# A change to a kernel

A Trainium2 kernel in raw Bass. Each change is traced through the code before it is run; then its result is given, and at the end why.

## The inputs

From the reference program:

~~~python
kernel_name = 'mk_seq_postln_d1_jaxref_r4_d93ed7'
~~~

The reference program's inputs, by name, type and shape:

~~~text
L0_attn_x: float32 [2, 2048, 256]
L0_attn_w_dw: float32 [256, 3]
L0_attn_w_pw: float32 [256, 256]
L0_attn_w_qkv: float32 [768, 256]
L0_attn_w_o: float32 [256, 256]
L0_attn_w_gate: float32 [256, 256]
L0_attn_b_gate: float32 [256]
L0_attn_ln_g: float32 [256]
L0_attn_ln_b: float32 [256]
L0_attn_w_moe_gate: float32 [4, 256]
L0_attn_w1: float32 [4, 1024, 256]
L0_attn_b1: float32 [4, 1024]
L0_attn_w2: float32 [4, 256, 1024]
L0_attn_b2: float32 [4, 256]
L0_ffn_W_router: float32 [256, 8]
L0_ffn_b_router: float32 [8]
L0_ffn_W1: float32 [8, 256, 1024]
L0_ffn_b1: float32 [8, 1024]
L0_ffn_W2: float32 [8, 1024, 256]
L0_ffn_b2: float32 [8, 256]
~~~

## The kernel

This version passes the check below. Parts that the changes do not touch are left out, as marked.

~~~python
from contextlib import ExitStack
import numpy as np
import concourse.bass as bass
from concourse import mybir
ALU = mybir.AluOpType
ACT = mybir.ActivationFunctionType
AX = mybir.AxisListType
F32 = mybir.dt.float32
F16 = mybir.dt.float16
U32 = mybir.dt.uint32
I32 = mybir.dt.int32
P = 128
B, T, D = 2, 2048, 256
NTOK = B * T
KD = D // P
CH = P
NCH = NTOK // CH
BLK = 512
CPB = BLK // CH
NBLK = NTOK // BLK
BPB = T // BLK
H, DH = 16, 16
NP = 4 * H * DH
HE = DH + 1
E1, FF = 4, 1024
FC = FF // P
E2 = 8
W1C, W2C = KD * FF, FC * D
WC = W1C + W2C
TILE = 256
CAP = NTOK + 2 * TILE
LEAST = 2 * NTOK // TILE
MOST = LEAST + E2
SCALE = 256.0
INV = 1.0 / SCALE
NR = 8
NG = NCH // NR
EPS = 1e-5
PW, QKV, WO, WG, MG, RT = 0, 512, 2048, 2560, 3072, 3080
SMALL = 3096
# ... lines 41 to 45 left out
T_DVE = ["kS", "keep", "mask0", "mask1", "mask2", "mask3", "den", "rden", "attn", "kvt",
         "kvadd", "alo", "g2", "x3", "bn", "aggr", "h0", "hlo", "gmax", "ngmax", "rsum", "gw"]
T_ACT = ["qS", "qT", "ahi", "hhi", "gexp"]
T_PE = ["phit", "score", "av", "kv", "at", "wo", "ht", "lg"]
T_POOL = ["clear", "xres", "veps", "rstd", "hg", "hb"]
R_DVE = ["bn", "aggr", "x5", "xlo", "lg", "top", "dlt", "topi", "m1", "m2", "m12", "rank", "p1", "p2",
         "cnt", "idx", "pos"]
# ... lines 53 to 58 stand in the diff
        def sb(name, shape, dt=F32):
            return ctx.enter_context(nc.sbuf_tensor(name, shape, dt))
        def ps(name):
            return ctx.enter_context(nc.psum_tensor(name, [P, 512], F32))
        def sem(name):
            return ctx.enter_context(nc.semaphore(name))
        xg = nc.dram_tensor("expert_rows", [E2 * CAP, D], F32, kind="Internal")
        yg = nc.dram_tensor("expert_out", [(MOST + E2) * TILE, D], F32, kind="Internal")
        stage = sb("stage", [P, 2, W1C])
        small_hi, small_lo = sb("small_hi", [P, SMALL], F16), sb("small_lo", [P, SMALL], F16)
        w_hi, w_lo = sb("w_hi", [P, E1, WC], F16), sb("w_lo", [P, E1, WC], F16)
        wdw_s = sb("wdw_s", [P, KD * 3])
        rows_s = sb("rows_s", [P, 3 * D + E2])
# ... lines 72 to 81 left out
        MO = {}
        o = 0
        for name, n in (("ident", P), ("causal", P), ("block", H // 2 * HE), ("even", 1), ("odd", 1),
                        ("keep", NCH + 1), ("new", NCH + 1), ("iota8", E2), ("base", E2)):
            MO[name] = masks_s[:, o:o + n]
            o += n
        ident, causal = MO["ident"], MO["causal"]
# ... lines 89 to 95 stand in the diff
        xTb = sb("xTb", [P, 2, KD, BLK + 2])
        yT = sb("yT", [P, KD, CH])
        y_hi, y_lo = sb("y_hi", [P, KD, CH], F16), sb("y_lo", [P, KD, CH], F16)
        x2T = sb("x2T", [P, KD, CH + 1])
        x2_hi, x2_lo = sb("x2_hi", [P, KD, CH], F16), sb("x2_lo", [P, KD, CH], F16)
        dT, d_hi, d_lo = yT, y_hi, y_lo
        vext = sb("vext", [P, H, HE])
        x2tok = sb("x2tok", [P, D])
        gz, gt = sb("gz", [P, D]), sb("gt", [P, D])
        r1, r2, rq = sb("r1", [P, 2 * D]), sb("r2", [P, 2 * D]), sb("rq", [P, 2 * D])
        phm, phe = r1, r2
        phi = sb("phi", [P, 2 * D])
        qTs = r2[:, D:2 * D].rearrange("p (k n) -> p k n", k=KD)
        sm = sb("sm", [P, 4, 4, CH])
        parts = sm[:, :, :, :].rearrange("p a b n -> p (a b n)").bitcast(F16)
        qp, kp = (parts[:, n * NP:(n + 1) * NP].rearrange("p (h c d) -> p h c d", c=4, d=DH) for n in range(2))
        qS, kS = (parts[:, n * NP:(n + 1) * NP].rearrange("p (g n) -> p g n", n=CH) for n in (2, 3))
# ... lines 113 to 122 stand in the diff
        acc = sb("acc", [P, 2, CPB, D])
        s32 = sb("s32", [P, 2, BLK])
        h_hi, h_lo = sb("h_hi", [P, 4, BLK], F16), sb("h_lo", [P, 4, BLK], F16)
        pbn, pmv, prstd = sb("pbn", [P, 6]), sb("pmv", [P, 2]), sb("prstd", [P, 1])
        px_hi, px_lo = sb("px_hi", [P, KD, CH], F16), sb("px_lo", [P, KD, CH], F16)
        plg = sb("plg", [P, E2])
        top8 = sb("top8", [P, 8])
        topi = sb("topi", [P, 8], U32)
        m1, m2, m12 = sb("m1", [P, E2]), sb("m2", [P, E2]), sb("m12", [P, E2], F16)
        rank = sb("rank", [P, E2])
        count = sb("count", [P, E2])
        junk = sb("junk", [P, 2, E2])
        posf, pos = sb("posf", [P, 2]), sb("pos", [P, NCH, 2])
        idx, idx8 = sb("idx", [P, 2], U32), sb("idx8", [P, NR, 2], U32)
        cf, ci, ct = sb("cf", [P, E2]), sb("ci", [P, E2], I32), sb("ct", [P, E2], I32)
# ... lines 138 to 143 stand in the diff
        u_hi, u_lo = (t[:, :, :].rearrange("p a (b n) -> p (a b) n", n=TILE) for t in (h_hi, h_lo))
        shift = junk[:, 0, :]
        move, moved = (g2[:, n * 2 * NCH:(n + 1) * 2 * NCH].rearrange("p (c a) -> p c a", a=2) for n in range(2))
        posy = g2[:, 4 * NCH:6 * NCH].rearrange("p (c a) -> p c a", a=2).bitcast(U32)
        dlt, wexp, wone = sb("dlt", [P, NCH]), *(kvt[:, 1, n * NCH:(n + 1) * NCH] for n in range(2))
        wt = sb("wt", [P, 2, NCH])
        rows8 = w_hi[:, :, :].rearrange("p e c -> p (e c)").bitcast(F32)[:, 0:NR * 2 * D]\
            .rearrange("p (r n d) -> p r n d", r=NR, n=2)
        fin = w_lo[:, :, :].rearrange("p e c -> p (e c)").bitcast(F32)[:, 0:2 * NR * D]\
# ... lines 153 to 159 stand in the diff
        U = [A[1], A[2], A[3], Hb[0]]
        l_const, l_x, l_xT = sem("l_const"), sem("l_x"), sem("l_xT")
        l_stage = [sem(f"l_stage{i}") for i in range(2)]
        whi_done = sem("whi_done")
        passed = sem("passed")
        stage_used = sem("stage_used")
        small_split = sem("small_split")
        wch = sem("wch")
        w_ready = sem("w_ready")
        cst = sem("cst")
        b2_act, b2_dve = sem("b2_act"), sem("b2_dve")
        fdve, fact, fpe = sem("fdve"), sem("fact"), sem("fpe")
        tdve, tact, tpe, tpool = sem("tdve"), sem("tact"), sem("tpe"), sem("tpool")
# ... lines 173 to 178 stand in the diff
        u1_done, relu_done, uhi_done, ulo_done, u2_done, y_done, y_out = (
            sem(n) for n in ("u1_done", "relu_done", "uhi_done", "ulo_done", "u2_done", "y_done", "y_out"))
        wexp_done = sem("wexp_done")
        l_y = [sem(f"l_y{i}") for i in range(NR)]
        sum_done, stat_done, feps, frstd, normed = (
            sem(n) for n in ("sum_done", "stat_done", "feps", "frstd", "normed"))
        idx8_done, fin_out = sem("idx8_done"), [sem(f"fin_out{n}") for n in range(2)]
        def at(steps, q, name):
# ... lines 187 to 192 stand in the diff
                    wait(s, at(steps, q - 1, name)) if wait else eng.wait_ge(s, at(steps, q - 1, name))
        def pairs(ap):
            return ap.rearrange("p (g two) -> p g two", two=2)
        def cols(w, off, n):
            return w[:, off:off + KD * n].rearrange("p (k n) -> p k n", k=KD)
        block = ctx.enter_context(nc.Block())
        @block.sync
        def _(sp):
            for dst, src in ((masks_s[:, :], masks), (wdw_s[:, :], wdw), (rows_s[:, :], rows.partition_broadcast(P)),
                             (b1_s[:, :], moe1_b), (b1r_s[:, :], moe2_b), (b2_f, b2rows),
                             (rope_s[:, :, :, :], rope)):
                sp.dma_start(dst, src).then_inc(l_const, 16)
# ... lines 205 to 219 left out
            for n in range(2 * E1):
                sp.wait_ge(stage_used, n + 1)
                sp.dma_start(stage[:, n % 2, :], moe1[:, n * W1C:(n + 1) * W1C]).then_inc(l_stage[n % 2], 16)
                if n < NBLK - 1:
                    load_x(n + 1)
            sp.wait_ge(cst, 4)
            for e in range(E2):
                sp.dma_start(xg[e * CAP:e * CAP + TILE, :].rearrange("(s p) d -> p s d", p=P),
                             zeros[:, :].unsqueeze(1).broadcast_to([P, TILE // P, D])).then_inc(z_done, 16)
            for n in range(2):
                sp.wait_ge(stage_used, 2 * E1 + n + 1)
                sp.dma_start(stage[:, n % 2, :], moe2[0, :, n * W1C:(n + 1) * W1C]).then_inc(l_stage[n % 2], 16)
# ... lines 232 to 259 stand in the diff
                sp.wait_ge(normed, (i + 1) * NR)
                sp.dma_start(out[i * NR * P:(i + 1) * NR * P, :].rearrange("(r p) d -> p r d", p=P), fin[:, i % 2, :, :])\
                  .then_inc(fin_out[i % 2], 16)
            for n in range(2):
                sp.wait_ge(fin_out[n], 16 * (NG // 2))
        @block.tensor
        def _(pe):
            pe.sem_inc(rpe, len(R_PE))
            pe.sem_inc(xt_done, 1)
            pe.sem_inc(u2_done, 1)
            mm = nc.tensor.matmul
            def three(outp, wl, xl, first=True, last=True):
                n = len(wl[0])
                for k in range(n):
                    for i, (a, b) in enumerate(((0, 0), (0, 1), (1, 0))):
                        ins = mm(outp, wl[a][k], xl[b][k], start=first and k == 0 and i == 0,
                                 stop=last and k == n - 1 and i == 2, skip_group_check=True)
                return ins
            def ks(t, off=0, n=None):
                return [t[:, k, off:off + n] if n else t[:, k, :] for k in range(KD)]
            def front_pw(q):
                pe.wait_ge(fdve, at(F_DVE, q, "ylo"))
                before_chunk(pe, q, (tdve, T_DVE, "kvt"))
                for eh in range(KD):
                    ins = three(A[1][:, eh * P:(eh + 1) * P],
# ... lines 285 to 287 left out
            def front_qkv(q):
# ... lines 289 to 297 left out
                for k in range(KD):
                    ins = nc.tensor.transpose(A[0][:, D + k * P:D + (k + 1) * P], x2T[:, k, 1:CH + 1], ident)
                ins.then_inc(fpe, 1)
            def phit(q):
# ... lines 302 to 307 left out
                for n in range(KD):
                    ins = nc.tensor.transpose(A[3][:, n * P:(n + 1) * P], phi[:, n * P:(n + 1) * P], ident)
                ins.then_inc(tpe, 1)
            def score(q):
                pe.wait_ge(tact, at(T_ACT, q, "qT"))
                pe.wait_ge(tdve, at(T_DVE, q, "kS"))
                for h in range(H):
                    bank, o, r = (h % 2) * 2 + h // 8, (h % 8) // 2 * CH, (h % 2) * 64
                    ins = mm(A[bank][:, o:o + CH], kS[r:r + 3 * DH, h // 2, :], qS[r:r + 3 * DH, h // 2, :],
                             start=True, stop=True, skip_group_check=True)
                ins.then_inc(tpe, 1)
            def av(q, between):
                pe.wait_ge(tdve, at(T_DVE, q, "mask3"))
                for half in range(KD):
# ... lines 322 to 324 left out
                    for h8 in range(H // 2):
                        if between and h8 in (1, 4, 7):
                            next(between)
                        ins = mm(A[0][:, o + h8 * HE:o + (h8 + 1) * HE], sm[:, (h8 % 2) * 2 + half, h8 // 2, :],
                                 vext[:, half * H // 2 + h8, :], start=False, stop=True, skip_group_check=True)
                ins.then_inc(tpe, 1)
                for half in range(KD):
                    ins = mm(A[1][:, half * H // 2 * HE:(half + 1) * H // 2 * HE], phi[:, D + half * P:D + (half + 1) * P],
                             vext[:, half * H // 2:(half + 1) * H // 2, :], start=True, stop=True, skip_group_check=True)
                ins.then_inc(tpe, 1)
            def at_(q):
                pe.wait_ge(tdve, at(T_DVE, q, "attn"))
                for k in range(KD):
                    ins = nc.tensor.transpose(A[2][:, k * P:(k + 1) * P], attn[:, k * P:(k + 1) * P], ident)
# ... lines 339 to 343 left out
            def ht(q):
                pe.wait_ge(tpool, at(T_POOL, q, "hb"))
                for k in range(KD):
                    ins = nc.tensor.transpose(A[3][:, D + k * P:D + (k + 1) * P], h0[:, k * P:(k + 1) * P], ident)
                ins.then_inc(tpe, 1)
            def lg(q, b, j):
# ... lines 350 to 353 left out
            def g1(b, n, i):
# ... lines 355 to 364 left out
                for k in range(KD):
                    for m, (a, x_) in enumerate(((0, 0), (0, 1), (1, 0))):
                        ins = mm(Hb[n % 2][:, :], ws[a][k], xs[x_][k], start=k == 0 and m == 0,
# ... lines 368 to 371 left out
            def g2_(n, i):
# ... lines 373 to 382 left out
                for t in range(CPB):
                    w = [t2[:, e, W1C + c * D:W1C + (c + 1) * D] for t2 in (w_hi, w_lo)]
                    ins = three(Yb[t // 2][:, (t % 2) * D:(t % 2 + 1) * D],
# ... lines 386 to 388 left out
            def post_xt(p):
                pe.wait_ge(rdve, at(R_DVE, p, "x5"))
                for k in range(KD):
                    ins = nc.tensor.transpose(A[0][:, k * P:(k + 1) * P], px5[:, k * P:(k + 1) * P], ident)
# ... lines 393 to 402 left out
            def step(b, i, j, ffn=True, att=True, post=True):
                q = (i + 1) * CPB + j
                p = (i - 1) * CPB + j
                for c in range(FC):
                    if att:
                        if c == 0: phit(q)
                        if c == 1: score(q)
                        if c == 2: av(q, g1(b, j * FC + c, i) if ffn else None)
                        if c == 3: at_(q); front_pw(q + 1)
                    if post:
                        if c == 3: post_xt(p)
                        if c == 4: post_rl(p)
                        if c == 5: post_rk(p)
                    if att:
                        if c == 5: front_qkv(q + 1)
                    if ffn and not (att and c == 2):
                        for _ in g1(b, j * FC + c, i):
                            pass
                    if att:
                        if c == 3: wo(q)
                        if c == 5: ht(q)
                        if c == 6: lg(q, b + 1, j)
                    if ffn:
                        n = j * FC + c - 2
                        if n >= 0:
                            g2_(n, i)
                        elif not (isinstance(i, int) and i == 0):
                            g2_(n + E1 * FC, i - 1)
            pe.wait_ge(small_split, 4)
            pe.wait_ge(cst, 9)
# ... lines 433 to 439 left out
            with pe.Fori(0, (NBLK - 2) // 2) as i:
                for b in (1, 2):
                    for j in range(CPB):
                        step(b, 2 * i + b, j)
            pe.wait_ge(fact, at(F_ACT, NCH, "gt"))
            for j in range(CPB):
# ... lines 446 to 453 stand in the diff
                    pe.wait_ge(xtlo_done, g)
                for s in range(2):
                    for k in range(KD):
                        ins = nc.tensor.transpose(A[0][:, k * TILE + s * P:k * TILE + (s + 1) * P],
                                                  xin[:, s, k * P:(k + 1) * P], ident)
                ins.then_inc(xt_done, 1)
            transposes(0)
            with pe.Fori(0, E2 // 2) as ep:
                for s in range(2):
# ... lines 463 to 466 left out
                    pe.sem_inc(passed, 1)
                    with pe.Fori(0, nt) as t:
# ... lines 469 to 471 left out
                        for n in range(FC + 4):
# ... lines 473 to 480 left out
                            if n >= 4:
# ... lines 482 to 490 left out
                                for r in range(2):
                                    ins = three(Yb[0][:, r * D:(r + 1) * D],
                                                [[u_hi[:, c, r * P:(r + 1) * P]], [u_lo[:, c, r * P:(r + 1) * P]]], w,
                                                first=False, last=c == FC - 1)
                        ins.then_inc(u2_done, 1)
        @block.vector
        def _(dve):
# ... lines 498 to 501 left out
            def split_lo(out_, in_, hi, scale=1.0):
                return V.scalar_tensor_tensor(out=out_, in0=in_, scalar=scale, in1=hi, op0=ALU.mult, op1=ALU.subtract)
            def front_conv(q, b, j, i):
                xt = xTb[:, b % 2]
# ... lines 506 to 519 left out
            def front_x2(q, b, j):
                xt = xTb[:, b % 2]
# ... lines 522 to 570 left out
            def tail_mask(q):
                dve.wait_ge(tpe, at(T_PE, q, "score"))
                for j in range(4):
                    V.tensor_tensor(sm[:, j, :, :], A[j][:, :].rearrange("p (m n) -> p m n", m=4),
                                    causal.unsqueeze(1).broadcast_to([P, 4, CH]), ALU.mult).then_inc(tdve, 1)
            def tail_attn(q):
                o = A[0][:, 0:H * HE].rearrange("p (h e) -> p h e", e=HE)
                dve.wait_ge(tpe, at(T_PE, q, "av"))
                V.tensor_scalar(den[:, :].unsqueeze(2), o[:, :, DH:HE], 1e-6, None, ALU.add).then_inc(tdve, 1)
                dve.wait_ge(tdve, at(T_DVE, q, "den"))
                V.reciprocal(rden[:, :], den[:, :]).then_inc(tdve, 1)
                dve.wait_ge(tdve, at(T_DVE, q, "rden"))
                V.tensor_tensor(attn[:, :].rearrange("p (h d) -> p h d", d=DH), o[:, :, 0:DH],
                                rden[:, :].unsqueeze(2).broadcast_to([P, H, DH]), ALU.mult).then_inc(tdve, 1)
                dve.wait_ge(tpe, at(T_PE, q, "kv"))
                V.tensor_tensor(kvt[:, :, :], A[1][:, 0:H * HE].rearrange("p (k n) -> p k n", k=KD),
                                MO["block"].unsqueeze(1).broadcast_to([P, KD, H // 2 * HE]), ALU.mult).then_inc(tdve, 1)
                dve.wait_ge(tdve, at(T_DVE, q, "kvt"))
# ... lines 589 to 595 stand in the diff
                dve.sem_inc(passed, 1)
                V.bn_aggr(mv_[:, :], bn_[:, :]).then_inc(sem_, 1)
            def tail_x3(q):
                dve.wait_ge(tpe, at(T_PE, q, "wo"))
                V.scalar_tensor_tensor(out=g2[:, :], in0=gt[:, :], scalar=1.0, in1=A[3][:, 0:D],
                                       op0=ALU.add, op1=ALU.mult).then_inc(tdve, 1)
                dve.wait_ge(tdve, at(T_DVE, q, "g2"))
                V.scalar_tensor_tensor(out=x3[:, :], in0=g2[:, :], scalar=0.5 * INV, in1=x2tok[:, :],
                                       op0=ALU.mult, op1=ALU.add).then_inc(tdve, 1)
                dve.wait_ge(tdve, at(T_DVE, q, "x3"))
                norm(tdve, T_DVE, q, bn, mv, x3[:, :], ("bn",))
            def tail_h0(q):
                dve.wait_ge(tpool, at(T_POOL, q, "rstd"))
                V.tensor_scalar(h0[:, :], x3[:, :], mv[:, 0:1], rstd[:, 0:1], ALU.subtract, ALU.mult).then_inc(tdve, 1)
# ... lines 610 to 666 left out
                V.tensor_scalar(m1[:, :], MO["iota8"], topi[:, 0:1], None, ALU.is_equal).then_inc(rdve, 1)
                V.tensor_scalar(m2[:, :], MO["iota8"], topi[:, 1:2], None, ALU.is_equal).then_inc(rdve, 1)
# ... lines 669 to 681 left out
            def step(b, i, j, ffn=True, att=True, post=True, w_split=False):
# ... lines 683 to 685 left out
                for c in range(FC):
# ... lines 687 to 728 left out
                            front_conv(q + 2, b + 1 + (j >= CPB - 2), (j + 2) % CPB, i + 1 + (j >= CPB - 2))
                        if c == 7: tail_gate(q, b + 1, j)
                    if w_split:
                        if c == 1: split_half_lo(2 * j)
                        if c == 4: split_half_lo(2 * j + 1)
                    if ffn and c not in (0, 3, FC - 1):
                        hlo(j * FC + c, i)
# ... lines 736 to 742 stand in the diff
            V.memset(parts, 0.0).then_inc(cst, 1)
            dve.wait_ge(l_const, 16 * 7)
            V.tensor_tensor(before[:, :], causal, ident, ALU.subtract).then_inc(cst, 1)
            V.tensor_copy(count[:, :], MO["base"]).then_inc(cst, 1)
            V.tensor_copy(ident16[:, :], ident).then_inc(cst, 1)
            dve.wait_ge(cst, 9)
# ... lines 749 to 755 left out
            split_lo(b2_l, b2_f[:, 0:nb], b2_h, SCALE).then_inc(b2_dve, 1)
# ... lines 757 to 772 left out
            dve.wait_ge(z_done, 16 * E2)
            with dve.Fori(0, (NBLK - 2) // 2) as i:
                for b in (1, 2):
                    for j in range(CPB):
                        step(b, 2 * i + b, j)
            for j in range(CPB):
# ... lines 779 to 792 stand in the diff
            link(V.tensor_scalar(ct[:, :], ci[:, :], TILE.bit_length() - 1, None, ALU.arith_shift_right))
            link(V.tensor_copy(ctf[:, :], ct[:, :]))
            link(V.tensor_scalar(tabf[:, 0:E2], ctf[:, :], 1.0, None, ALU.max))
            link(V.memset(cf[:, :], 0.0))
            link(V.tensor_tensor_scan(cum[:, :], tabf[:, 0:E2], cf[:, :], 0.0, ALU.add, ALU.add))
# ... lines 798 to 803 stand in the diff
            for e in range(1, E2):
                link(V.tensor_tensor(cf[:, 0:1], shift[:, e:e + 1], shift[:, e - 1:e], ALU.subtract))
# ... lines 806 to 814 stand in the diff
                    .then_inc(xtlo_done, 1)
            dve.wait_ge(tab_ready, 1)
            tile_lo(0)
            with dve.Fori(0, E2) as e:
                nt = dve.value_load(tab[0:1, bass.ds(e, 1)], min_val=1, max_val=NTOK // TILE)
                tb = dve.value_load(tab[0:1, bass.ds(e + E2, 1)], min_val=0, max_val=MOST)
                with dve.Fori(0, nt) as t:
                    g = dve.snap(tb + t)
                    for c in range(FC):
                        dve.wait_ge(uhi_done, g * FC + c + 1)
                        V.tensor_tensor(u_lo[:, c, :], u32t[:, c % 4, :], u_hi[:, c, :], ALU.subtract).then_inc(ulo_done, 1)
# ... lines 826 to 859 left out
        def _(act):
# ... lines 861 to 863 left out
            def copy(out_, in_, scale=1.0):
                return S.activation(out_, in_, ACT.Copy, scale=scale)
# ... lines 866 to 884 left out
            def front_hi(q):
                act.wait_ge(fdve, at(F_DVE, q, "phi"))
                for n, to in enumerate((qp[:, :, 0:2, :], kp[:, :, 0:3:2, :])):
                    copy(to, phi[:, n * D:(n + 1) * D].rearrange("p (h d) -> p h d", d=DH).unsqueeze(2)
                         .broadcast_to([P, H, 2, DH])).then_inc(fact, 1)
            def tail_T(q):
                act.wait_ge(tpe, at(T_PE, q, "phit"))
                copy(qS, A[1][:, :].bitcast(F16).rearrange("p (g n) -> p g n", n=CH)).then_inc(tact, 1)
# ... lines 893 to 899 stand in the diff
                     A[3][:, D:2 * D].rearrange("p (k n) -> p k n", k=KD)).then_inc(tact, 1)
            def tail_gexp(q):
                act.wait_ge(tdve, at(T_DVE, q, "ngmax"))
                S.activation(ge[:, :], A[3][:, 0:E1], ACT.Exp, bias=gn[:, 0:1], scale=INV, accum_out=gs[:, 0:1])\
                    .then_inc(tact, 1)
            def silu(n, i):
# ... lines 906 to 910 left out
                S.activation(s32[:, n % 2, :], Hb[n % 2][:, :], ACT.Silu, bias=b1_s[:, e * FC + c:e * FC + c + 1],
                             scale=INV).then_inc(silu_done, 1)
# ... lines 913 to 919 left out
            def step(b, i, j, ffn=True, att=True, post=True, w_split=False):
                q = (i + 1) * CPB + j
                for c in range(FC):
                    if att:
                        if c == 0: tail_T(q)
                        if c == 3: tail_ahi(q); front_x2(q + 1)
                        if c == 5: front_evac(q + 1)
                        if c == 6: tail_hhi(q, b + 1, j); front_exp(q + 1); tail_gexp(q); front_gt(q + 1); front_hi(q + 1)
                    if post and c == 3:
                        post_xhi((i - 1) * CPB + j)
                    if ffn and c == 0:
                        if j > 0:
                            silu(j * FC - 1, i)
                        elif not (isinstance(i, int) and i == 0):
                            silu(E1 * FC - 1, i - 1)
                    if ffn and c < FC - 1:
                        silu(j * FC + c, i)
                    if att:
                        if c == 7: front_yhi(q + 2)
                    if w_split:
                        if c == 1: split_half_hi(2 * j)
                        if c == 4: split_half_hi(2 * j + 1)
# ... lines 942 to 965 left out
            for j in range(CPB):
                step(0, 0, j, post=False)
            with act.Fori(0, (NBLK - 2) // 2) as i:
                for b in (1, 2):
                    for j in range(CPB):
                        step(b, 2 * i + b, j)
# ... lines 972 to 980 stand in the diff
                if not (isinstance(g, int) and g == 0):
                    act.wait_ge(u1_done, g * FC)
                copy(xt_hi[:, :, :], A[0][:, :].rearrange("p (k n) -> p k n", k=KD)).then_inc(xthi_done, 1)
            act.wait_ge(tab_ready, 1)
            tile_hi(0)
            with act.Fori(0, E2) as e:
# ... lines 987 to 1007 left out
        def _(pool):
            pool.sem_inc(rpool, len(R_POOL))
            G = nc.gpsimd
            def wait(s, value):
                pool.wait_ge(s, value)
                pool.sem_inc(passed, 1)
            def split(src, hi, lo, waits):
# ... lines 1015 to 1017 left out
                G.tensor_copy(hi, src).then_inc(wch, 1)
                wait(wch, k + 2)
                G.tensor_tensor(lo, src, hi, ALU.subtract).then_inc(wch, 1)
                wait(wch, k + 3)
                pool.sem_inc(stage_used, 1)
                pool.sem_inc(w_ready, 1)
            def tail(q, b, j):
                wait(tpe, at(T_PE, q, "av"))
                G.memset(parts[:, 0:2 * NP].rearrange("p (h c d) -> p h c d", c=4, d=DH)[:, :, 3, :], 0.0)\
                    .then_inc(tpool, 1)
                wait(tdve, at(T_DVE, q, "x3"))
                G.tensor_tensor(acc[:, b % 2, j, :], xall[:, bass.ds(q, 1), :].rearrange("p a d -> p (a d)"), x3[:, :],
                                ALU.add).then_inc(tpool, 1)
# ... lines 1031 to 1037 stand in the diff
                G.tensor_tensor(h0[:, :], h0[:, :], rows_s[:, 2 * D:3 * D], ALU.add).then_inc(tpool, 1)
            def post_rstd(p):
# ... lines 1040 to 1046 stand in the diff
            def post_scatter(p):
                wait(rdve, at(R_DVE, p, "idx"))
                for n in range(2):
                    G.indirect_dma_start(xg[:, :], bass.IndirectOffsetOnAxis(idx[:, n:n + 1], 0), px5[:, :], None)\
                        .then_inc(scat, 16)
                wait(scat, 32 * (p + 1))
                pool.sem_inc(rpool, 1)
            def step(b, i, j, ffn=True, att=True, post=True):
                if post:
                    post_rstd((i - 1) * CPB + j)
                    post_keep((i - 1) * CPB + j)
                if att:
                    if j == 0:
                        wait(l_x, 16 * (i + 2))
                    tail((i + 1) * CPB + j, b + 1, j)
                if post:
                    post_scatter((i - 1) * CPB + j)
            def split_half(n):
                wait(l_stage[n % 2], 16 * (n // 2 + 2))
                hi, lo = (w[:, 0, (n % 2) * W1C:(n % 2 + 1) * W1C] for w in (e_hi, e_lo))
                split(stage[:, n % 2, :], hi, lo, n)
            for n in range(2):
                wait(small_split, 2 * (n + 1))
                pool.sem_inc(stage_used, 1)
            wait(cst, 2)
            for j in range(CPB):
                step(-1, -1, j, ffn=False, post=False)
                for n in range(2):
                    wait(w_ready, 2 * j + n + 1)
                    pool.sem_inc(stage_used, 1)
            for j in range(CPB):
                step(0, 0, j, post=False)
            wait(z_done, 16 * E2)
            with pool.Fori(0, (NBLK - 2) // 2) as i:
                for b in (1, 2):
                    for j in range(CPB):
# ... lines 1083 to 1093 stand in the diff
                    e = 2 * ep + s
                    tb = pool.value_load(tab[0:1, bass.ds(e + E2, 1)], min_val=0, max_val=MOST)
                    wait(u2_done, tb + 1)
                    if s == 0:
                        wait(g2_done, NBLK * E1 * FC)
                    for n in range(2):
                        wait(l_stage[n], 16 * (E1 + 3 + e))
                        split(stage[:, n, :], *(w[:, 1 - s, n * W1C:(n + 1) * W1C] for w in (e_hi, e_lo)),
# ... lines 1102 to 1108 stand in the diff
                        wait(l_y[r], 32 * i)
                G.tensor_copy(idx8[:, :, :], posy[:, i * NR:(i + 1) * NR, :]).then_inc(idx8_done, 1)
                wait(idx8_done, i + 1)
                for r in range(NR):
                    if i:
                        wait(sum_done, 2 * ((i - 1) * NR + r + 1))
                    for n in range(2):
                        G.indirect_dma_start(rows8[:, r, n, :], None, yg[0:MOST * TILE, :],
# ... lines 1117 to 1124 stand in the diff
    at, ff = "L0_attn_", "L0_ffn_"
    x = f[at + "x"]
    xpad = np.concatenate([np.zeros((B, 2, D), x.dtype), x], axis=1)
    xT = np.ascontiguousarray(xpad.transpose(2, 0, 1).reshape(KD, P, B, T + 2).transpose(1, 0, 2, 3))
    small = np.concatenate([part(f[at + n].T) for n in ("w_pw", "w_qkv", "w_o", "w_gate", "w_moe_gate")]
                           + [part(f[ff + "W_router"])], axis=1)
    wdw = f[at + "w_dw"].reshape(KD, P, 3).transpose(1, 0, 2).reshape(P, -1)
# ... lines 1132 to 1136 left out
    moe2 = np.stack([np.concatenate([part(f[ff + "W1"][e]),
# ... lines 1138 to 1169 left out
~~~

## The check

Each version is built for the chip and then run in the instruction-level simulator with its race detector on. The run must end, and the outputs must be finite and agree with the reference within bounds. A version can fail by a data race, a semaphore race, a deadlock, NaN or inf, wrong values, a read of memory that it has not written, or a refusal by the build. The simulator fills memory that was never written with NaN and refuses most reads of bytes that still belong to an earlier tile. The race detector takes semaphore waits and drains, with what follows from them, as order. Queue order serves between TensorE's matmuls and transposes, except in the row-tile case below; on another engine it does not order a compute instruction's write after an earlier compute instruction's read, whatever the distance. It also counts as data races, when nothing orders them, two engines on one PSUM bank and 32-partition quadrant, reads included; two matmuls from different row tiles of one tiling mode into one bank and quadrant; and two Pool instructions in which different Q7 cores both read or both write the same 16 partitions, the cores being counted from each operand's start partition. A wait on an engine's compute instruction covers its earlier compute instructions. Most reads of SBUF or PSUM bytes last written under another tensor's name are refused, padding included.

## Change 1, to the kernel above

~~~diff
--- before.py
+++ after.py
@@ -53,6 +53,10 @@
 R_ACT = ["xhi"]
 R_PE = ["xt", "rl", "rk"]
 R_POOL = ["veps", "rstd", "keepx", "sent"]
+L_DVE = ["bn", "aggr", "x5", "xlo0", "xlo1", "lg", "top", "dlt", "topi", "m", "m12", "rank", "pos4", "cnt", "idx", "pos"]
+L_ACT = ["xhi0", "xhi1"]
+L_PE = ["xt", "rl", "rk"]
+L_POOL = ["veps", "rstd"]
 def build(nc, x, xT, small, wdw, rows, moe1, moe1_b, moe2, moe2_b, b2rows, rope, masks, out):
     nc.disable_value_cache = True
     with ExitStack() as ctx:
@@ -89,7 +93,8 @@
         ident16 = sb("ident16", [P, P], F16)
         before = sb("before", [P, P], F16)
         ones = sb("ones", [P, P], F16)
-        mhalf = sb("mhalf", [P, 1])
+        mhalves = sb("mhalves", [P, NR])
+        mhalf = mhalves[:, 0:1]
         px5 = sb("px5", [P, D])
         zeros = px5
         xall = sb("xall", [P, NCH, D])
@@ -113,10 +118,10 @@
         state, kvt = sb("state", [P, KD, H // 2 * HE]), sb("kvt", [P, KD, H // 2 * HE])
         den, rden = sb("den", [P, H]), sb("rden", [P, H])
         attn = rq[:, 0:D]
-        a_hi, a_lo = sb("a_hi", [P, KD, CH], F16), sb("a_lo", [P, KD, CH], F16)
         g2, x3 = gz, sb("x3", [P, D])
         bn, mv, rstd = sb("bn", [P, 6]), sb("mv", [P, 2]), sb("rstd", [P, 1])
         h0 = sb("h0", [P, D])
+        a_hi, a_lo = (h0[:, n * P:(n + 1) * P].bitcast(F16).rearrange("p (k n) -> p k n", k=KD) for n in range(2))
         hT_hi, hT_lo = sb("hT_hi", [P, 2, KD, BLK], F16), sb("hT_lo", [P, 2, KD, BLK], F16)
         gm, gn, ge, gs, gr = sb("gm", [P, 1]), sb("gn", [P, 1]), sb("ge", [P, E1]), sb("gs", [P, 1]), sb("gr", [P, 1])
         gw = sb("gw", [P, 2, CPB, E1])
@@ -138,6 +143,16 @@
         ctf, cum = sb("ctf", [P, E2]), sb("cum", [P, E2])
         tabf = sb("tabf", [P, 3 * E2 + 1])
         tab = sb("tab", [P, 3 * E2 + 1], I32)
+        p_last = NCH - CPB
+        o4 = [0]
+        def cut4(n):
+            o4[0] += CPB * n
+            return r1[:, o4[0] - CPB * n:o4[0]].rearrange("p (j n) -> p j n", n=n)
+        bn4, mv4, rstd4, lg4, top4, topi4 = cut4(6), cut4(2), cut4(1), cut4(E2), cut4(8), cut4(8).bitcast(U32)
+        m4, rank4, junk4, pos4, idx4 = [cut4(E2), cut4(E2)], cut4(E2), [cut4(E2), cut4(E2)], cut4(2), cut4(2).bitcast(U32)
+        m12_4 = cut4(E2 // 2).bitcast(F16)
+        xhi4, xlo4 = (parts[:, n * CPB * D:(n + 1) * CPB * D].rearrange("p (j k n) -> p j k n", j=CPB, k=KD)
+                      for n in range(2))
         xin, ysb = acc[:, 0, 0:2, :], acc[:, 1, 0:2, :]
         xt_hi, xt_lo = hT_hi[:, 0, :, 0:TILE], hT_lo[:, 0, :, 0:TILE]
         u32t = s32[:, :, :].rearrange("p a (b n) -> p (a b) n", n=TILE)
@@ -153,7 +168,6 @@
             .rearrange("p (g r d) -> p g r d", g=2, r=NR)
         fbn, fmv = sb("fbn", [P, NR, 6]), sb("fmv", [P, NR, 2])
         fve, frs = sb("fve", [P, NR]), sb("frs", [P, NR])
-        mhalf8 = kvt[:, 0, 0:NR]
         A = [ps(f"A{i}") for i in range(4)]
         Hb = [ps(f"H{i}") for i in range(2)]
         Yb = [ps(f"Y{i}") for i in range(2)]
@@ -173,6 +187,7 @@
         rdve, ract, rpe, rpool = sem("rdve"), sem("ract"), sem("rpe"), sem("rpool")
         g1_done, silu_done, hhi_done, hlo_done, g2_done, comb_done = (
             sem(n) for n in ("g1_done", "silu_done", "hhi_done", "hlo_done", "g2_done", "comb_done"))
+        ldve, lact, lpe, lpool = sem("ldve"), sem("lact"), sem("lpe"), sem("lpool")
         z_done, scat, tail_done = sem("z_done"), sem("scat"), sem("tail_done")
         cnt_chain, tab_ready = sem("cnt_chain"), sem("tab_ready")
         l_xin, xt_done, xthi_done, xtlo_done = sem("l_xin"), sem("xt_done"), sem("xthi_done"), sem("xtlo_done")
@@ -187,6 +202,8 @@
             if steps in (R_DVE, R_ACT, R_PE, R_POOL):
                 q = q + 1
             return q * len(steps) + (steps.index(name) + 1)
+        def last(steps, name):
+            return steps.index(name) + 1
         def before_chunk(eng, q, *waits, wait=None):
             for s, steps, name in waits:
                 if not (isinstance(q, int) and q == 0):
@@ -232,28 +249,38 @@
             for n in range(2, NBLK + 1):
                 sp.wait_ge(fdve, at(F_DVE, CPB * (n - 2) + CPB - 1, "x2"))
                 load_xT(n)
+            def load_expert(e, x_):
+                for n in range(2):
+                    sp.wait_ge(stage_used, 2 * E1 + 2 * x_ + n + 1)
+                    sp.dma_start(stage[:, n, :], moe2[bass.ds(e, 1), :, n * W1C:(n + 1) * W1C]
+                                 .rearrange("a p c -> p (a c)")).then_inc(l_stage[n], 16)
+            def end_list(e):
+                first = sp.value_load(tab[0:1, bass.ds(2 * E2 + e, 1)], min_val=0, max_val=E2 * CAP - TILE)
+                sp.dma_start(xg[bass.ds(first, TILE), :].rearrange("(s p) d -> p s d", p=P),
+                             zeros[:, :].unsqueeze(1).broadcast_to([P, TILE // P, D])).then_inc(tail_done, 16)
+            load_expert(1, 1)
             sp.wait_ge(tab_ready, 1)
             sp.wait_ge(z_done, 16 * E2)
-            for e in range(E2):
-                first = sp.value_load(tab[0:1, 2 * E2 + e:2 * E2 + e + 1], min_val=e * CAP, max_val=e * CAP + NTOK)
-                sp.dma_start(xg[bass.ds(first, TILE), :].rearrange("(s p) d -> p s d", p=P),
-                             zeros[:, :].unsqueeze(1).broadcast_to([P, TILE // P, D])).then_inc(tail_done, 16)
-            ng = sp.value_load(tab[0:1, 3 * E2:3 * E2 + 1], min_val=LEAST, max_val=MOST)
-            sp.dma_start(yg[bass.ds(ng * TILE, E2 * TILE), :].rearrange("(s p) d -> p s d", p=P),
-                         zeros[:, :].unsqueeze(1).broadcast_to([P, E2 * TILE // P, D])).then_inc(tail_done, 16)
-            sp.wait_ge(tail_done, 16 * (E2 + 1))
+            end_list(0)
             sp.wait_ge(scat, 32 * NCH)
-            with sp.Fori(0, E2) as e:
+            def expert(e, more):
                 nt = sp.value_load(tab[0:1, bass.ds(e, 1)], min_val=1, max_val=NTOK // TILE)
                 tb = sp.value_load(tab[0:1, bass.ds(e + E2, 1)], min_val=0, max_val=MOST)
-                for n in range(2):
-                    sp.wait_ge(stage_used, 2 * E1 + 3 + n + 2 * e)
-                    sp.dma_start(stage[:, n, :], moe2[bass.ds((e + 1) % E2, 1), :, n * W1C:(n + 1) * W1C]
-                                 .rearrange("a p c -> p (a c)")).then_inc(l_stage[n], 16)
+                sp.wait_ge(tail_done, 16 * (e + 1))
+                if more:
+                    end_list(e + 1)
                 with sp.Fori(0, nt) as t:
                     sp.wait_ge(xt_done, tb + t + 1)
                     sp.dma_start(xin[:, :, :], xg[bass.ds(e * CAP + t * TILE, TILE), :]
                                  .rearrange("(s p) d -> p s d", p=P)).then_inc(l_xin, 16)
+                if more:
+                    load_expert((e + 2) % E2, e + 2)
+            with sp.Fori(0, E2 - 1) as e:
+                expert(e, True)
+            expert(E2 - 1, False)
+            ng = sp.value_load(tab[0:1, 3 * E2:3 * E2 + 1], min_val=LEAST, max_val=MOST)
+            sp.dma_start(yg[bass.ds(ng * TILE, E2 * TILE), :].rearrange("(s p) d -> p s d", p=P),
+                         zeros[:, :].unsqueeze(1).broadcast_to([P, E2 * TILE // P, D])).then_inc(tail_done, 16)
             sp.wait_ge(xt_done, ng + 1)
             sp.dma_start(xin[:, :, :], xg[0:TILE, :].rearrange("(s p) d -> p s d", p=P)).then_inc(l_xin, 16)
             for i in range(NG):
@@ -446,8 +473,27 @@
                 step(NBLK - 1, NBLK - 1, j, att=False)
             for n in (2, 1):
                 g2_(E1 * FC - n, NBLK - 1)
-            for j in range(CPB):
-                step(NBLK, NBLK, j, ffn=False, att=False)
+            pe.wait_ge(ldve, last(L_DVE, "x5"))
+            for j in range(CPB):
+                for k in range(KD):
+                    ins = nc.tensor.transpose(A[j // 2][:, (j % 2) * D + k * P:(j % 2) * D + (k + 1) * P],
+                                              xall[:, p_last + j, k * P:(k + 1) * P], ident)
+            ins.then_inc(lpe, 1)
+            pe.wait_ge(ldve, last(L_DVE, "xlo1"))
+            for j in range(CPB):
+                ins = three(A[2][:, j * E2:(j + 1) * E2], [ks(xhi4[:, j]), ks(xlo4[:, j])],
+                            [ks(cols(small_hi, RT, E2)), ks(cols(small_lo, RT, E2))])
+            ins.then_inc(lpe, 1)
+            pe.wait_ge(ldve, last(L_DVE, "m12"))
+            for j in range(CPB):
+                mm(A[3][:, j * E2:(j + 1) * E2], before[:, :], m12_4[:, j, :], start=True, stop=j == 0, skip_group_check=True)
+                for jj in range(j):
+                    mm(A[3][:, j * E2:(j + 1) * E2], ones[:, :], m12_4[:, jj, :], start=False, stop=jj == j - 1,
+                       skip_group_check=True)
+            for jj in range(CPB):
+                ins = mm(A[3][:, CPB * E2:(CPB + 1) * E2], ones[:, :], m12_4[:, jj, :], start=jj == 0,
+                         stop=jj == CPB - 1, skip_group_check=True)
+            ins.then_inc(lpe, 1)
             def transposes(g):
                 pe.wait_ge(l_xin, 16 * (g + 1))
                 if not (isinstance(g, int) and g == 0):
@@ -589,7 +635,7 @@
                 V.tensor_tensor(state[:, :, :], state[:, :, :], kvt[:, :, :], ALU.add).then_inc(tdve, 1)
             def tail_alo(q):
                 dve.wait_ge(tact, at(T_ACT, q, "ahi"))
-                split_lo(a_lo[:, :, :], A[2][:, 0:D].rearrange("p (k n) -> p k n", k=KD), a_hi[:, :, :]).then_inc(tdve, 1)
+                split_lo(a_lo, A[2][:, 0:D].rearrange("p (k n) -> p k n", k=KD), a_hi).then_inc(tdve, 1)
             def norm(sem_, steps, q, bn_, mv_, src, names):
                 V.bn_stats(bn_[:, :], src).then_inc(sem_, 1)
                 dve.wait_ge(sem_, at(steps, q, names[0]))
@@ -736,7 +782,7 @@
             def row_chunk(q):
                 return q % (T // CH)
             V.memset(ones[:, :], 1.0).then_inc(cst, 1)
-            V.memset(mhalf[:, :], -0.5).then_inc(cst, 1)
+            V.memset(mhalves[:, :], -0.5).then_inc(cst, 1)
             V.memset(state[:, :, :], 0.0).then_inc(cst, 1)
             V.memset(zeros[:, :], 0.0).then_inc(cst, 1)
             V.memset(b2_row[:, :], 0.0).then_inc(cst, 1)
@@ -779,14 +825,65 @@
                 step(NBLK - 1, NBLK - 1, j, att=False)
             hlo(E1 * FC - 1, NBLK - 1)
             comb(E1 - 1, NBLK - 1, NBLK - 1)
-            for j in range(CPB):
-                step(NBLK, NBLK, j, ffn=False, att=False)
+            dve.wait_ge(comb_done, NBLK * E1 * CPB)
+            for j in range(CPB):
+                ins = V.bn_stats(bn4[:, j, :], acc[:, (NBLK - 1) % 2, j, :])
+            ins.then_inc(ldve, 1)
+            dve.wait_ge(ldve, last(L_DVE, "bn"))
+            dve.sem_inc(passed, 1)
+            for j in range(CPB):
+                ins = V.bn_aggr(mv4[:, j, :], bn4[:, j, :])
+            ins.then_inc(ldve, 1)
+            dve.wait_ge(lpool, last(L_POOL, "rstd"))
+            for j in range(CPB):
+                ins = V.tensor_scalar(xall[:, p_last + j, :], acc[:, (NBLK - 1) % 2, j, :], mv4[:, j, 0:1], rstd4[:, j, 0:1],
+                                      ALU.subtract, ALU.mult)
+            ins.then_inc(ldve, 1)
+            for n in range(2):
+                dve.wait_ge(lact, last(L_ACT, f"xhi{n}"))
+                split_lo(xlo4[:, 2 * n:2 * n + 2], A[n][:, :].rearrange("p (j k n) -> p j k n", j=2, k=KD),
+                         xhi4[:, 2 * n:2 * n + 2]).then_inc(ldve, 1)
+            dve.wait_ge(lpe, last(L_PE, "rl"))
+            V.scalar_tensor_tensor(out=lg4, in0=A[2][:, 0:CPB * E2].rearrange("p (j e) -> p j e", j=CPB), scalar=INV,
+                                   in1=rows_s[:, 3 * D:3 * D + E2].unsqueeze(1).broadcast_to([P, CPB, E2]),
+                                   op0=ALU.mult, op1=ALU.add).then_inc(ldve, 1)
+            dve.wait_ge(ldve, last(L_DVE, "lg"))
+            dve.sem_inc(passed, 1)
+            for j in range(CPB):
+                ins = V.max(top4[:, j, :], lg4[:, j, :])
+            ins.then_inc(ldve, 1)
+            dve.wait_ge(ldve, last(L_DVE, "top"))
+            dve.sem_inc(passed, 1)
+            V.tensor_tensor(dlt[:, p_last:NCH].unsqueeze(2), top4[:, :, 1:2], top4[:, :, 0:1], ALU.subtract).then_inc(ldve, 1)
+            for j in range(CPB):
+                ins = V.max_index(topi4[:, j, :], top4[:, j, :], lg4[:, j, :])
+            ins.then_inc(ldve, 1)
+            dve.wait_ge(ldve, last(L_DVE, "topi"))
+            for j in range(CPB):
+                for n in range(2):
+                    ins = V.tensor_scalar(m4[n][:, j, :], MO["iota8"], topi4[:, j, n:n + 1], None, ALU.is_equal)
+            ins.then_inc(ldve, 1)
+            dve.wait_ge(ldve, last(L_DVE, "m"))
+            V.tensor_tensor(m12_4, m4[0], m4[1], ALU.add).then_inc(ldve, 1)
+            dve.wait_ge(lpe, last(L_PE, "rk"))
+            V.tensor_tensor(rank4, A[3][:, 0:CPB * E2].rearrange("p (j e) -> p j e", j=CPB),
+                            count[:, :].unsqueeze(1).broadcast_to([P, CPB, E2]), ALU.add).then_inc(ldve, 1)
+            dve.wait_ge(ldve, last(L_DVE, "rank"))
+            for j in range(CPB):
+                for n in range(2):
+                    ins = V.tensor_tensor_reduce(junk4[n][:, j, :], m4[n][:, j, :], rank4[:, j, :], 1.0, 0.0, ALU.mult, ALU.add,
+                                                 pos4[:, j, n:n + 1])
+            ins.then_inc(ldve, 1)
+            V.tensor_tensor(count[:, :], count[:, :], A[3][:, CPB * E2:(CPB + 1) * E2], ALU.add).then_inc(ldve, 1)
+            dve.wait_ge(ldve, last(L_DVE, "pos4"))
+            V.tensor_copy(idx4, pos4).then_inc(ldve, 1)
+            V.tensor_copy(pos[:, p_last:NCH, :], pos4).then_inc(ldve, 1)
             chain = [0]
             def link(ins):
                 chain[0] += 1
                 ins.then_inc(cnt_chain, 1)
                 dve.wait_ge(cnt_chain, chain[0])
-            dve.wait_ge(rdve, at(R_DVE, NCH - 1, "pos"))
+            dve.wait_ge(ldve, last(L_DVE, "pos"))
             link(V.tensor_tensor(cf[:, :], count[:, :], MO["base"], ALU.subtract))
             link(V.tensor_scalar(cf[:, :], cf[:, :], float(TILE - 1), None, ALU.add))
             link(V.tensor_copy(ci[:, :], cf[:, :]))
@@ -798,6 +895,10 @@
             link(V.tensor_tensor(tabf[:, E2:2 * E2], cum[:, :], tabf[:, 0:E2], ALU.subtract))
             link(V.tensor_copy(tabf[:, 2 * E2:3 * E2], count[:, :]))
             link(V.tensor_copy(tabf[:, 3 * E2:3 * E2 + 1], cum[:, E2 - 1:E2]))
+            dve.wait_ge(rpool, at(R_POOL, NCH - CPB - 1, "sent"))
+            link(V.memset(zeros[:, :], 0.0))
+            link(V.tensor_copy(tab[:, :], tabf[:, :]))
+            dve.sem_inc(tab_ready, 1)
             link(V.tensor_scalar(shift[:, :], tabf[:, E2:2 * E2], float(TILE), None, ALU.mult))
             link(V.tensor_tensor(shift[:, :], shift[:, :], MO["base"], ALU.subtract))
             link(V.memset(move[:, :, :], 0.0))
@@ -806,9 +907,6 @@
                 link(V.tensor_scalar(moved[:, :, :], pos[:, :, :], float(e * CAP), cf[:, 0:1], ALU.is_ge, ALU.mult))
                 link(V.tensor_tensor(move[:, :, :], move[:, :, :], moved[:, :, :], ALU.add))
             link(V.tensor_tensor(posy[:, :, :], pos[:, :, :], move[:, :, :], ALU.add))
-            dve.wait_ge(rpool, at(R_POOL, NCH - 1, "sent"))
-            link(V.memset(zeros[:, :], 0.0))
-            V.tensor_copy(tab[:, :], tabf[:, :]).then_inc(tab_ready, 1)
             def tile_lo(g):
                 dve.wait_ge(xthi_done, g + 1)
                 split_lo(xt_lo[:, :, :], A[0][:, :].rearrange("p (k n) -> p k n", k=KD), xt_hi[:, :, :])\
@@ -893,7 +991,7 @@
                 copy(qTs[:, :, :], A[3][:, 0:D].rearrange("p (k n) -> p k n", k=KD)).then_inc(tact, 1)
             def tail_ahi(q):
                 act.wait_ge(tpe, at(T_PE, q, "at"))
-                copy(a_hi[:, :, :], A[2][:, 0:D].rearrange("p (k n) -> p k n", k=KD)).then_inc(tact, 1)
+                copy(a_hi, A[2][:, 0:D].rearrange("p (k n) -> p k n", k=KD)).then_inc(tact, 1)
             def tail_hhi(q, b, j):
                 act.wait_ge(tpe, at(T_PE, q, "ht"))
                 copy(hT_hi[:, b % 2, :, j * CH:(j + 1) * CH],
@@ -972,9 +1070,10 @@
             for j in range(CPB):
                 step(NBLK - 1, NBLK - 1, j, att=False)
             silu(E1 * FC - 1, NBLK - 1)
-            for j in range(CPB):
-                step(NBLK, NBLK, j, ffn=False, att=False)
-            act.wait_ge(rdve, at(R_DVE, NCH - 1, "dlt"))
+            act.wait_ge(lpe, last(L_PE, "xt"))
+            for n in range(2):
+                copy(xhi4[:, 2 * n:2 * n + 2], A[n][:, :].rearrange("p (j k n) -> p j k n", j=2, k=KD)).then_inc(lact, 1)
+            act.wait_ge(ldve, last(L_DVE, "dlt"))
             S.activation(wexp[:, :], dlt[:, :], ACT.Exp).then_inc(wexp_done, 1)
             def tile_hi(g):
                 act.wait_ge(xt_done, g + 2)
@@ -1031,7 +1130,7 @@
                 wait(tdve, at(T_DVE, q, "aggr"))
                 G.tensor_scalar(rstd[:, :], mv[:, 1:2], EPS, 1.0, ALU.add, ALU.mult).then_inc(tpool, 1)
                 wait(tpool, at(T_POOL, q, "veps"))
-                G.tensor_tensor(rstd[:, :], rstd[:, :], mhalf[:, :], ALU.pow).then_inc(tpool, 1)
+                G.tensor_tensor(rstd[:, :], rstd[:, :], mhalf, ALU.pow).then_inc(tpool, 1)
                 wait(tdve, at(T_DVE, q, "h0"))
                 G.tensor_tensor(h0[:, :], h0[:, :], rows_s[:, D:2 * D], ALU.mult).then_inc(tpool, 1)
                 wait(tpool, at(T_POOL, q, "hg"))
@@ -1040,7 +1139,7 @@
                 wait(rdve, at(R_DVE, p, "aggr"))
                 G.tensor_scalar(prstd[:, :], pmv[:, 1:2], EPS, 1.0, ALU.add, ALU.mult).then_inc(rpool, 1)
                 wait(rpool, at(R_POOL, p, "veps"))
-                G.tensor_tensor(prstd[:, :], prstd[:, :], mhalf[:, :], ALU.pow).then_inc(rpool, 1)
+                G.tensor_tensor(prstd[:, :], prstd[:, :], mhalf, ALU.pow).then_inc(rpool, 1)
             def post_keep(p):
                 wait(rdve, at(R_DVE, p, "x5"))
                 G.tensor_copy(xall[:, bass.ds(p, 1), :].rearrange("p a d -> p (a d)"), px5[:, :]).then_inc(rpool, 1)
@@ -1083,11 +1182,18 @@
                         step(b, 2 * i + b, j)
             for j in range(CPB):
                 step(NBLK - 1, NBLK - 1, j, att=False)
-                if j >= 2:
+                if j in (1, 2):
                     wait(g2_done, ((NBLK - 1) * E1 + 1) * FC)
-                    split_half(2 * E1 + j - 2)
-            for j in range(CPB):
-                step(NBLK, NBLK, j, ffn=False, att=False)
+                    split_half(2 * E1 + j - 1)
+            wait(ldve, last(L_DVE, "aggr"))
+            G.tensor_scalar(rstd4, mv4[:, :, 1:2], EPS, 1.0, ALU.add, ALU.mult).then_inc(lpool, 1)
+            wait(lpool, last(L_POOL, "veps"))
+            G.tensor_tensor(rstd4, rstd4, mhalves[:, 0:CPB].unsqueeze(2), ALU.pow).then_inc(lpool, 1)
+            wait(ldve, last(L_DVE, "idx"))
+            for j in range(CPB):
+                for n in range(2):
+                    G.indirect_dma_start(xg[:, :], bass.IndirectOffsetOnAxis(idx4[:, j, n:n + 1], 0), xall[:, p_last + j, :],
+                                         None).then_inc(scat, 16)
             wait(tab_ready, 1)
             with pool.Fori(0, E2 // 2) as ep:
                 for s in range(2):
@@ -1102,7 +1208,7 @@
                               2 * E1 + 2 + 2 * e + n)
             ng = pool.value_load(tab[0:1, 3 * E2:3 * E2 + 1], min_val=1, max_val=MOST)
             wait(y_out, 16 * (ng + 1))
-            G.memset(mhalf8, -0.5).then_inc(feps, 1)
+            wait(tail_done, 16 * (E2 + 1))
             for i in range(NG):
                 if i:
                     for r in range(NR):
@@ -1117,8 +1223,8 @@
                                              bass.IndirectOffsetOnAxis(idx8[:, r, n:n + 1], 0)).then_inc(l_y[r], 16)
                 wait(stat_done, 2 * NR * (i + 1))
                 G.tensor_scalar(fve[:, :], fmv[:, :, 1], EPS, 1.0, ALU.add, ALU.mult).then_inc(feps, 1)
-                wait(feps, i + 2)
-                G.tensor_tensor(frs[:, :], fve[:, :], mhalf8[:, :], ALU.pow).then_inc(frstd, 1)
+                wait(feps, i + 1)
+                G.tensor_tensor(frs[:, :], fve[:, :], mhalves[:, :], ALU.pow).then_inc(frstd, 1)
 def _layout(a):
     f = {k: np.ascontiguousarray(np.asarray(v)) for k, v in a.items()}
     part = lambda m: m.reshape(KD, P, -1).transpose(1, 0, 2).reshape(P, -1)
~~~

### Trace

1. Hunks in order.
- Name lists `L_DVE` (16), `L_ACT` (2), `L_PE` (3), `L_POOL` (2); semaphores `ldve`, `lact`, `lpe`, `lpool`; helper `last`.
- `mhalf` becomes column 0 of `mhalves` [P,8]; `mhalf8` (in `kvt`) goes.
- `a_hi`, `a_lo` move into `h0`.
- Pieces cut from `r1`; `xhi4`, `xlo4` from `parts`.
- SP: `load_expert`, `end_list`, `expert`; the yg clear moves to the end.
- PE, DVE, ACT, Pool: the last block's four post steps become one batch over banks A[0] to A[3].
- DVE: `tab_ready` is raised earlier.
- Pool: second-phase halves are split at j=1,2; `feps` counts shift by one.

2. Size and names of the `r1` cuts: 6+2+1+8+8+8=33, m4 16, rank4 8, junk4 16, pos4 2, idx4 2, m12_4 4: 81 words times CPB=4 is 324 of 512. `m12_4` is [P,4,4] F32 seen as [P,4,8] F16. `xhi4` and `xlo4` take 2048 of the 4096 F16 of `parts`. Every piece lies under one tensor name and is written before it is read.

3. Can `a_hi` in `h0` collide? `h0`(q-1) is last read by PE `ht(q-1)`. ACT `tail_ahi(q)` waits `tpe` "at"(q), a later PE instruction, which covers `ht(q-1)`; that one waited for Pool's "hb". DVE `tail_alo` waits `tact` "ahi". DVE overwrites `h0` in `tail_h0` after waiting `tpe` "wo" in `tail_x3`; `wo` consumes both halves, so it follows `alo`, whose own read of `a_hi` is thereby before the write. Bytes: 128 words hold 256 F16 each. Ordered.

4. Old users of `r1`, `parts`. The front of chunk 32 still runs (`at(F_ACT, NCH, "gt")`) and may use them. DVE's first batch write comes after all of block 7's `hlo` and `comb`, whose inputs come from ACT's later `silu`s and PE's later matmuls, so earlier ACT and PE work is covered. ACT writes `xhi4` after `lpe` "xt", which follows `ldve` "x5", which follows `lpool` "rstd"; Pool's "clear" is behind that.

5. `ldve` by hand: bn 1, aggr 2, x5 3, xlo0 4, xlo1 5, lg 6, top 7, dlt 8, topi 9, m 10, m12 11, rank 12, pos4 13, cnt 14, idx 15, pos 16. This matches `L_DVE`. Reads after writes on DVE each have a wait, such as aggr on bn, top on lg, m on topi, m12 on m, pos4 on rank, idx on pos4. `count` is rewritten after "rank" was waited for, so its earlier read is ordered. `lact` 1,2; `lpe` 1,2,3; `lpool` 1,2 agree too. The target `NBLK * E1 * CPB` = 128 for `comb_done` rests on `comb`, which is left out.

6. Banks. PE transposes j=0,1 to A[0], j=2,3 to A[1], each 512 columns. ACT copies A[0], then A[1]; DVE takes A[n] only after `xhi{n}`, so the pair works on different banks. Router logits go to A[2] after "xlo1", ranks to A[3] after "m12"; DVE reads A[2] after "rl" and A[3] after "rk". In A[3] each group opens with start=True and closes before the next opens; the Trainium skill's PSUM page says a first matmul clears bits and not data, so closed sums stay. Chunk j gets its own prefix plus ones over jj<j, and columns 32:40 the total. Values are right.

7. Chunk coverage: the last ordinary posts reach p=(7-1)*4+3=27, so `p_last`=28. The zeros memset waits for "sent" of 27; `px5` is not used by the batch, which keeps x5 in `xall`. Pool's residual reads of `xall` precede its "rstd", which DVE awaits. Scatter total: 32*28+8*16=1024=32*NCH.

8. Does early `tab_ready` expose anything? `link(V.tensor_copy(tab...))` waits for completion before `sem_inc`, so tab and zeros are complete. The shift chain after it writes `junk`, `g2`, `cf`, and `posy`. Pool reads `posy` only after `y_out`, behind tiles needing `ulo_done` from DVE, which come after the chain. Closed.

9. Stage counting. Pool gives 2+8=10, then `split_half(8)`, `(9)` give 11, 12. `load_expert(1, 1)` waits 8+2+0+1=11 and 12. For e=0 the next waits 13, 14, raised by Pool's split for e=0; e=6 loads expert 0 with 25, 26. Loads per slot: 6 before, then 8, so 14; Pool at e=7 asks 16*(4+3+7)=16*14. `split_half(8)` asks 16*6, met. At j=1 Pool waits for expert 0's g2 in block 7, which PE issues at j=1, c=1, needing only posts already served.

10. Deadlock with loads after the tile loop? SP's `load_expert(e+2)` needs split(e), which needs `u2_done` of tb(e)+1, so groups before expert e. The last of those may need the first tile of e, which SP has already loaded. With nt=1, expert e+1's first tile waits for split(e), and split(e) does not need that tile. For e=0 the initial `sem_inc(u2_done, 1)` serves. No cycle.

11. DRAM. `end_list(0)` runs before `sp.wait_ge(scat, 32 * NCH)` while the eight last scatters may be in flight. Is this a race? It writes rows count[0] to count[0]+255; scatters for expert 0 land below count[0], and expert 1 begins at CAP=NTOK+512. The bytes differ. A detector going by the whole `xg[:, :]` would object, but then the original pair of scatters with no wait between would collide as well. Later `end_list(e+1)` writes a tail that no load of expert e touches; `tail_done` 16*(e+1) precedes reading expert e. The yg clear starts at ng*TILE, above all outputs, and Pool waits 16*9 before gathering.

12. Pool operands: pow on [P,4,1] with `mhalves[:, 0:CPB].unsqueeze(2)`, SBUF only, after "veps". `feps` now starts at 0, and i+1 matches one increment per trip. A left-out wait on the old `rdve`/`rpool` values of chunk 31 would hang, but none is printed.

13. Forecast: nothing printed fails. The riskiest new access is `end_list(0)` beside unfinished scatters, closed by disjoint rows through `CAP = NTOK + 2 * TILE`. It is expected to pass.

Verdict before the run: it passes the check (chance of passing: 73 in 100).

### Result

The version passed the check.

## Why change 1 passed

A near version failed with a data race:

~~~text
RaceCondition: Single-core race (core 0)
READ(acc) without proper synchronization with prior op WRITE(acc) which is DVE instruction #2371, but this READ is only synchronized with DVE instructions through #2370.
Prior Instruction I-16868 : DVE TensorScalarPtr wait:S[comb_done]>=124 out=[dt.float32@acc_set+1024:[[2048, 128], [1, 256]]] in=[dt.float32@Y0_set:[[512, 128], [1, 256]], dt.float32@gw_set+19:[[32, 128], [1, 1]], dt.float32@acc_set+1024:[[2048, 128], [1, 256]]] op0=AluOpType.mult reverse0=False op1=AluOpType.add reverse1=False apply_transpose=False is_tensor_scalar_addr=False is_scalar_tensor_tensor=True is_tensor_tensor_scan=False negate_second_output=False  update:S[comb_done]++1
[cut]
~~~

From that version to this one:

~~~diff
--- before.py
+++ after.py
@@ -826,4 +826,5 @@
             hlo(E1 * FC - 1, NBLK - 1)
             comb(E1 - 1, NBLK - 1, NBLK - 1)
+            dve.wait_ge(comb_done, NBLK * E1 * CPB)
             for j in range(CPB):
                 ins = V.bn_stats(bn4[:, j, :], acc[:, (NBLK - 1) % 2, j, :])
~~~

The replaced DVE `step` calls likely carried their wait on `comb` in code that is left out. The new batch therefore has to state its own wait before it reads `acc`.

The likeliest place to break is the first DVE batch loop. `V.bn_stats(bn4[:, j, :], acc[:, (NBLK - 1) % 2, j, :])` reads what `comb(E1 - 1, NBLK - 1, NBLK - 1)` has just written on the same engine. `dve.wait_ge(comb_done, NBLK * E1 * CPB)` keeps it right: 8*4*4 = 128.

The near version lacks only that line. Its message names a DVE write at `acc_set+1024`, which is slot 1, j=0 (row 2048, slot 1024). It waits for `comb_done>=124` and adds 1, so four such writes give 128. The reader is likely the j=0 `bn_stats`; its instruction is cut from the message. It was synchronized through DVE #2370, and the write is #2371.

The deciding rule comes from the check and the message: only waits and drains, with what follows from them, order a DVE read after a DVE write. The Trainium skill's VectorE page likewise says the DRAIN does not make a same-engine read-after-write safe. It measured stale reads between consecutive operations, and one intervening operation removed them. What a chip would return for the j=0 pair, with three `comb` writes likely between, is not run.

The trace in hindsight. The forecast was right. Step 5 met the deciding line but checked only its target, "128", and left it resting on `comb`, which is left out; it did not ask what breaks without the wait. The printed 124, with one increment per write, confirms 128. Step 13 put the greatest risk at `end_list(0)`; the near run shows a real fault at `acc` instead. Step 3 leans on the left-out `wo`, step 4 on left-out front code, and step 10 on left-out group code. The pass settles, for the checker, the doubts of step 11 over unfinished scatters and of step 12 over stale waits on `rdve` or `rpool`.

To carry over. When a batch replaces per-chunk helpers on one VectorE queue, check that its first read is ordered behind the last write to that buffer, by a wait that covers that write (here `comb_done` with the full count) or an explicit drain, since queue order does not give it.
